# A change to a kernel

A Trainium2 kernel in Tile. Each change is traced through the code before it is run; then its result is given, and at the end why.

## The inputs

From the reference program:

~~~python
kernel_name = 'mk_flamingo_gated_d2_seqx_r4_61b352'
~~~

The reference program's inputs, by name, type and shape:

~~~text
x: float32 [4, 512, 512]
ctx_1024: float32 [4, 512, 256]
g_xattn: float32 [2]
g_ffn: float32 [2]
L0_xattn_Wq: float32 [128, 256]
L0_xattn_bq: float32 [128]
L0_xattn_Wk: float32 [128, 256]
L0_xattn_bk: float32 [128]
L0_ffn_pweight: float32 [512, 512, 4]
L0_ffn_nweight: float32 [512, 512, 4]
L0_ffn_exps: float32 [4]
L0_ffn_bexps: float32 [4]
L0_ffn_mask_weight: float32 [4]
L0_ffn_scale: float32 [1]
L0_ffn_pbias: float32 [512, 4]
L0_ffn_nbias: float32 [512, 4]
L0_ffn_biasscale: float32 [1]
L1_xattn_Wq: float32 [512, 2048]
L1_xattn_Wk: float32 [256, 2048]
L1_xattn_Wv: float32 [256, 2048]
L1_xattn_Wo: float32 [2048, 512]
L1_xattn_gq: float32 [128]
L1_xattn_gk: float32 [128]
L1_ffn_topk_idx: int32 [2, 256, 4]
L1_ffn_topk_weight: float32 [2, 256, 4]
L1_ffn_gate_weight: float32 [16, 352, 512]
L1_ffn_up_weight: float32 [16, 352, 512]
L1_ffn_down_weight: float32 [16, 512, 352]
~~~

## The kernel

This version passes the check below. Parts that the changes do not touch are left out, as marked.

~~~python
import heapq
from contextlib import ExitStack
import concourse.bass as bass
import concourse.tile as tile
from concourse import mybir
from concourse.masks import make_identity
from concourse._compat import with_exitstack
F32 = mybir.dt.float32
I32 = mybir.dt.int32
AF = mybir.ActivationFunctionType
ALU = mybir.AluOpType
AX = mybir.AxisListType
P = 128
NB = 4
S = 512
DM = 512
CD = 256
D = 128
H = 16
G = 2
NG = H // G
NE = 16
FF = 352
TOPK = 4
NBITS = 4
NC = S // P
KC = DM // P
CC = CD // P
FCH = [(0, 128), (128, 128), (256, 96)]
NSLOT = 2 * NE - 1
SPILL = 1
TB = 32
NT = P // TB
EPS = 1e-5
STEP = float(2**NBITS - 1)
MAGIC = 12582912.0
SMALL = {}
_at = 0
for _name, _n in (
    ("g_xattn", 2), ("g_ffn", 2), ("exps", NBITS), ("bexps", NBITS), ("mask", NBITS),
    ("scale", 1), ("biasscale", 1), ("bq", 1), ("bk", 1), ("gq", 1), ("gk", 1),
    ("pbias", KC * NBITS), ("nbias", KC * NBITS), ("topw", NC * TOPK),
):
    SMALL[_name] = (_at, _at + _n)
    _at += _n
NSMALL = _at
@with_exitstack
def tile_gated_decoder(
    ctx: ExitStack,
    tc: tile.TileContext,
    x_d: bass.AP,
    ctxT_d: bass.AP,
    small_d: bass.AP,
    topi_d: bass.AP,
    wq0_d: bass.AP,
    wk0_d: bass.AP,
    pw_d: bass.AP,
    nw_d: bass.AP,
    wq1_d: bass.AP,
    wk1_d: bass.AP,
    wv1_d: bass.AP,
    wo1_d: bass.AP,
    gate_d: bass.AP,
    up_d: bass.AP,
    down_d: bass.AP,
    out_d: bass.AP,
):
    nc = tc.nc
    const = ctx.enter_context(tc.tile_pool(name="const", bufs=1))
    work = ctx.enter_context(tc.tile_pool(name="work", bufs=2))
    tiny = ctx.enter_context(tc.tile_pool(name="tiny", bufs=8))
    psum = ctx.enter_context(tc.tile_pool(name="psum", bufs=2, space=bass.MemoryType.PSUM))
    dram = ctx.enter_context(tc.tile_pool(name="dram", bufs=1, space=bass.MemoryType.DRAM))
    layer0 = ExitStack()
    pool0 = layer0.enter_context(tc.tile_pool(name="layer0", bufs=2))
    def ps(tag, bufs):
        return psum.tile([P, 512], F32, tag=tag, bufs=bufs, name=tag)
    def ps_a():
        return ps("psA", 3)
    def ps_s():
        return ps("psS", 2)
    def ps_t():
        return ps("psT", 2)
    def ps_o():
        return ps("psO", 1)
    def big():
        return work.tile([P, 4, 512], F32, tag="big", bufs=2, name="big")
    def lnt():
        return work.tile([P, KC, S], F32, tag="lnT", bufs=2, name="lnT")
    def row(tag, bufs):
        return work.tile([P, 512], F32, tag=tag, bufs=bufs, name=tag)
    def col(n, tag):
        return tiny.tile([P, n], F32, tag=tag, name=tag)
    x_sb = const.tile([P, NB * NC, DM], F32, name="x_sb")
    ctxT_v = ctxT_d.rearrange("(c p) t -> p c t", p=P)
    x_v = x_d.rearrange("(t p) d -> p t d", p=P)
    out_v = out_d.rearrange("(t p) d -> p t d", p=P)
    ctxs = {}
    def load_ctx(b):
        t = work.tile([P, CC, S], F32, tag="ctx", name="ctx")
        for c in range(CC):
            nc.sync.dma_start(t[:, c, :], ctxT_v[:, c, b * S : (b + 1) * S])
        ctxs[b] = t
    def load_x(b):
        nc.sync.dma_start(x_sb[:, b * NC : (b + 1) * NC, :], x_v[:, b * NC : (b + 1) * NC, :])
    wq0 = const.tile([P, CC, D], F32, name="wq0")
    nc.sync.dma_start(wq0, wq0_d.rearrange("(c p) d -> p c d", p=P))
    load_ctx(0)
    wk0 = const.tile([P, CC, D], F32, name="wk0")
    nc.sync.dma_start(wk0, wk0_d.rearrange("(c p) d -> p c d", p=P))
    small = const.tile([P, NSMALL], F32, name="small")
    nc.sync.dma_start(small, small_d)
    load_x(0)
    load_ctx(1)
    topi = const.tile([P, NC * TOPK], I32, name="topi")
    ident = const.tile([P, P], F32, name="ident")
    make_identity(nc, ident)
    ones = const.tile([P, P], F32, name="ones")
    nc.gpsimd.memset(ones, 1.0)
    mhalf = const.tile([P, 16], F32, name="mhalf")
    nc.gpsimd.memset(mhalf, -0.5)
    same = const.tile([P, P], F32, name="same")
    nc.vector.tensor_reduce(
        same.rearrange("p (a r) -> p r a", r=TB)[:, :, 0],
        ident.rearrange("p (a r) -> p r a", r=TB), AX.X, ALU.add,
    )
    for a in range(1, P // TB):
        nc.vector.tensor_copy(same[:, a * TB : (a + 1) * TB], same[:, 0:TB])
    mine = const.tile([P, G * S // TB], F32, name="mine")
    nc.vector.tensor_reduce(
        mine[:, 0 : P // TB], ident.rearrange("p (a r) -> p a r", r=TB), AX.X, ALU.add
    )
    for c in range(1, G * NC):
        nc.vector.tensor_copy(mine[:, c * (P // TB) : (c + 1) * (P // TB)], mine[:, 0 : P // TB])
    def sm(name):
        lo, hi = SMALL[name]
        return small[:, lo:hi]
    tg = const.tile([P, 4], F32, name="tg")
    nc.scalar.activation(tg, small[:, 0:4], AF.Tanh)
    gqk = const.tile([P, 1], F32, name="gqk")
    nc.vector.tensor_scalar(gqk, sm("gq"), sm("gk"), float(D) ** -0.5, ALU.mult, ALU.mult)
    def rsqrt(out, v, n):
        nc.gpsimd.tensor_tensor(out, v, mhalf[:, :n], ALU.pow)
    def layernorm_rows(b):
        mv = tiny.tile([P, NC, 2], F32, tag="mv", name="mv")
        for c in range(NC):
            st = col(6, "st")
            nc.vector.bn_stats(st, x_sb[:, b * NC + c, :])
            nc.vector.bn_aggr(mv[:, c, :], st)
        ve = col(NC, "ve")
        nc.vector.tensor_scalar(ve, mv[:, :, 1], EPS, None, ALU.add)
        rs = col(NC, "rs")
        rsqrt(rs, ve, NC)
        return mv, rs
    def normalised(b, c, mv, rs):
        xn = row("xn", 2)
        nc.vector.tensor_scalar(
            xn, x_sb[:, b * NC + c, :], mv[:, c, 0:1], rs[:, c : c + 1], ALU.subtract, ALU.mult
        )
        return xn
    def layernorm_T(b):
        t = lnt()
        mv, rs = layernorm_rows(b)
        for c in range(NC):
            xn = normalised(b, c, mv, rs)
            pt = ps_t()
            for k in range(KC):
                nc.tensor.transpose(pt[:, k * P : (k + 1) * P], xn[:, k * P : (k + 1) * P], ident)
            nc.scalar.copy(
                t[:, :, c * P : (c + 1) * P], pt.rearrange("p (k q) -> p k q", k=KC)
            )
        return t
    def softmax(sc, scale=None):
        nmax = col(1, "nmax")
        nc.vector.tensor_reduce(nmax, sc, AX.X, ALU.max, negate=True)
        if scale is not None:
            sb = col(1, "sb")
            nc.vector.tensor_tensor(sb, nmax, scale, ALU.mult)
            nmax = sb
        e = row("prob", 3)
        den = col(1, "den")
        nc.scalar.activation(
            e, sc, AF.Exp, bias=nmax, scale=1.0 if scale is None else scale, accum_out=den
        )
        rden = col(1, "rden")
        nc.vector.reciprocal(rden, den)
        nc.vector.tensor_scalar(e, e, rden, None, ALU.mult)
        return e
    def transpose_probs(e, dst, c):
        pt = ps_t()
        for k in range(4):
            nc.tensor.transpose(pt[:, k * P : (k + 1) * P], e[:, k * P : (k + 1) * P], ident)
        src = pt.rearrange("p (k q) -> p k q", k=4)
        if c % 2:
            nc.scalar.copy(dst[:, :, c * P : (c + 1) * P], src)
        else:
            nc.vector.tensor_copy(dst[:, :, c * P : (c + 1) * P], src)
    def turn_probs(e, tP, c):
        nc.vector.transpose(tP[:, :, c, :], e.rearrange("p (j r) -> p j r", r=TB))
    def move_probs(tP):
        pT = work.tile([P, NT, NC, P], F32, tag="big", bufs=2, name="big")
        for g in range(NT):
            for t in range(NT):
                nc.sync.dma_start(
                    pT[t * TB : (t + 1) * TB, g].rearrange("r j q -> r (j q)"),
                    tP[g * TB : (g + 1) * TB, t * NC : (t + 1) * NC].rearrange("r j c q -> r (j c q)"),
                )
        return pT
    def add_to_x(t, src, gate):
        nc.vector.scalar_tensor_tensor(x_sb[:, t, :], src, gate, x_sb[:, t, :], ALU.mult, ALU.add)
    def l0_scores(b):
        qk = []
        for w, bias in ((wq0, sm("bq")), (wk0, sm("bk"))):
            pp = ps_a()
            for c in range(CC):
                nc.tensor.matmul(
                    pp, w[:, c, :], ctxs[b][:, c, :], start=(c == 0), stop=(c == CC - 1)
                )
            t = row("qT", 3)
            nc.scalar.activation(t, pp, AF.Identity, bias=bias)
            qk.append(t)
        es = []
        for c in range(NC):
            sc = ps_s()
            nc.tensor.matmul(sc, qk[0][:, c * P : (c + 1) * P], qk[1], start=True, stop=True)
            es.append(softmax(sc))
        return es
    def l0_apply(b, es):
        lx = layernorm_T(b)
        at = big()
        for c in range(NC):
            transpose_probs(es[c], at, c)
        for c in range(NC):
            pp = ps_a()
            for k in range(KC):
                nc.tensor.matmul(
                    pp, lx[:, k, c * P : (c + 1) * P], at[:, k, :], start=(k == 0), stop=(k == KC - 1)
                )
            add_to_x(b * NC + c, pp, tg[:, 0:1])
    em = const.tile([P, NBITS], F32, name="em")
    nc.scalar.activation(em, sm("mask"), AF.Tanh, scale=0.5)
    nc.vector.tensor_scalar(em, em, 1.0, 0.25, ALU.add, ALU.mult)
    nc.vector.tensor_tensor(em, em, sm("exps"), ALU.mult)
    nc.vector.tensor_scalar(em, em, sm("scale"), None, ALU.mult)
    w0 = work.tile([P, KC, DM], F32, tag="tP", bufs=2, name="w0")
    pw_v = pw_d.rearrange("(c p) n o -> c p n o", p=P)
    nw_v = nw_d.rearrange("(c p) n o -> c p n o", p=P)
    HB = NBITS // 2
    def load_bits(i):
        c, n = divmod(i, 2)
        pw = pool0.tile([P, HB, DM], F32, tag="pw", name="pw")
        nw = pool0.tile([P, HB, DM], F32, tag="nw", name="nw")
        nc.sync.dma_start(pw, pw_v[c, :, n * HB : (n + 1) * HB, :])
        nc.sync.dma_start(nw, nw_v[c, :, n * HB : (n + 1) * HB, :])
        return pw, nw
    def weigh_bits(i, pw, nw):
        c, n = divmod(i, 2)
        nc.scalar.activation(pw, pw, AF.Tanh, scale=0.5)
        nc.scalar.activation(nw, nw, AF.Tanh, scale=0.5)
        nc.gpsimd.tensor_tensor(pw, pw, nw, ALU.subtract)
        for j in range(HB):
            bit = n * HB + j
            e = em[:, bit : bit + 1]
            if bit == 0:
                nc.vector.tensor_scalar(w0[:, c, :], pw[:, j, :], e, None, ALU.mult)
            else:
                nc.vector.scalar_tensor_tensor(
                    w0[:, c, :], pw[:, j, :], e, w0[:, c, :], ALU.mult, ALU.add
                )
    bits = {0: load_bits(0)}
    load_x(1)
    bits[1] = load_bits(1)
    for b in range(2, NB):
        load_x(b)
    nc.sync.dma_start(topi, topi_d)
    es = l0_scores(0)
    for b in range(NB):
        load_ctx((b + 2) % NB)
        nxt = l0_scores(b + 1) if b + 1 < NB else None
        l0_apply(b, es)
        es = nxt
        for i in (2 * b, 2 * b + 1):
            weigh_bits(i, *bits[i])
            if i + 2 < 2 * KC:
                bits[i + 2] = load_bits(i + 2)
    def bcast(ap, shape):
        return ap.to_broadcast(shape)
    tw = const.tile([P, NC * TOPK], F32, name="tw")
    nc.vector.tensor_scalar(tw, sm("topw"), tg[:, 3:4], 0.5, ALU.mult, ALU.mult)
    posi = const.tile([P, TOPK, NC], I32, name="posi")
    rowi = const.tile([P, NSLOT], I32, name="rowi")
    wrow = const.tile([P, KC + len(FCH), NE], I32, name="wrow")
    over = const.tile([P, 1], I32, name="over")
    list_d = dram.tile([NSLOT * P, 1], I32, name="list_d")
    xn_d = dram.tile([S, DM], F32, name="xn_d")
    y_d = dram.tile([NSLOT * P, DM], F32, name="y_d")
    more_d = dram.tile([NSLOT * P, DM], F32, name="more_d")
    def route():
        def small_tile(shape, tag, dtype=F32):
            return pool0.tile(shape, dtype, tag=tag, bufs=1, name=tag)
        CE = [P, NC, NE]
        lower = small_tile([P, P], "lower")
        nc.gpsimd.affine_select(
            lower, ones, [[1, P]], ALU.is_gt, 0.0, base=0, channel_multiplier=-1
        )
        ei = small_tile([P, NE], "ei", I32)
        nc.gpsimd.iota(ei, [[1, NE]], base=0, channel_multiplier=0)
        ef = small_tile([P, NE], "ef")
        nc.vector.tensor_copy(ef, ei)
        toki = small_tile([P, NC], "toki", I32)
        nc.gpsimd.iota(toki, [[P, NC]], base=0, channel_multiplier=1)
        parti = small_tile([P, 1], "parti", I32)
        nc.gpsimd.iota(parti, [[0, 1]], base=0, channel_multiplier=1)
        partf = small_tile([P, 1], "partf")
        nc.vector.tensor_copy(partf, parti)
        zero = row("xg", 1)
        nc.gpsimd.memset(zero, 0.0)
        blank = y_d[(NE + SPILL) * P :, :].rearrange("(s p) d -> p s d", p=P)
        nc.gpsimd.dma_start(blank, zero.unsqueeze(1).broadcast_to([P, NSLOT - NE - SPILL, DM]))
        none = small_tile([P, NSLOT], "none", I32)
        nc.gpsimd.memset(none, 0)
        nc.gpsimd.dma_start(list_d.rearrange("(p b) o -> p (b o)", p=P), none)
        idx = small_tile([P, NC * TOPK], "idx")
# ... lines 324 to 369 left out
        nc.vector.tensor_tensor(jump, jump, isover, ALU.mult)
        nc.vector.tensor_tensor(jump, jump, blk, ALU.subtract)
        nc.vector.tensor_tensor(jump, jump, ef_b, ALU.add)
        pos = small_tile(CE, "pos")
        nc.vector.scalar_tensor_tensor(
            pos.rearrange("p c e -> p (c e)"), jump.rearrange("p c e -> p (c e)"), float(P),
            rank.rearrange("p c e -> p (c e)"), ALU.mult, ALU.add,
        )
        posf = small_tile([P, TOPK, NC], "posf")
        for k in range(TOPK):
            nc.vector.tensor_tensor(hit[:, k], hit[:, k], pos, ALU.mult)
            nc.vector.tensor_reduce(posf[:, k], hit[:, k], AX.X, ALU.add)
        nc.vector.tensor_copy(posi, posf)
        KE = [P, NE, NE]
        cmp = row("xgT", 1)[:, 0 : NE * NE].rearrange("p (k e) -> p k e", e=NE)
        nc.vector.tensor_tensor(
            cmp, upto.unsqueeze(1).broadcast_to(KE), ef.unsqueeze(2).broadcast_to(KE), ALU.is_le
        )
        oe = small_tile([P, NE], "oe")
        nc.vector.tensor_reduce(oe, cmp, AX.X, ALU.add)
        nc.vector.tensor_scalar(oe, oe, float(NE - 1), None, ALU.min)
        oer = small_tile([P, KC + len(FCH), NE], "oer")
        for k in range(KC + len(FCH)):
            size, at = (DM, k * P) if k < KC else (FF, (k - KC) * P)
            nc.vector.tensor_scalar(oer[:, k], oe, float(size), partf, ALU.mult, ALU.add)
            nc.vector.tensor_scalar(oer[:, k], oer[:, k], float(at), None, ALU.add)
        nc.vector.tensor_copy(wrow, oer)
        for k in range(TOPK):
            for c in range(NC):
                nc.gpsimd.indirect_dma_start(
                    out=list_d[:, :],
                    out_offset=bass.IndirectOffsetOnAxis(ap=posi[:, k, c : c + 1], axis=0),
                    in_=toki[:, c : c + 1],
                    in_offset=None,
                )
        nc.gpsimd.dma_start(rowi, list_d.rearrange("(b p) o -> p (b o)", p=P))
    db = const.tile([P, KC, NBITS], F32, name="db")
    dbf = db.rearrange("p c n -> p (c n)")
    nc.vector.tensor_tensor(dbf, sm("pbias"), sm("nbias"), ALU.subtract)
    bcol = const.tile([P, KC], F32, name="bcol")
    lo = SMALL["bexps"][0]
    nc.vector.tensor_scalar(bcol, db[:, :, 0], small[:, lo : lo + 1], None, ALU.mult)
    for n in range(1, NBITS):
        nc.vector.scalar_tensor_tensor(
            bcol, db[:, :, n], small[:, lo + n : lo + n + 1], bcol, ALU.mult, ALU.add
        )
    nc.vector.tensor_scalar(bcol, bcol, -1.0, 1.0, ALU.max, ALU.min)
    nc.vector.tensor_scalar(bcol, bcol, STEP, None, ALU.mult)
    nc.vector.tensor_scalar(bcol, bcol, MAGIC, None, ALU.add)
    nc.vector.tensor_scalar(bcol, bcol, MAGIC, None, ALU.subtract)
    nc.vector.tensor_scalar(bcol, bcol, 1.0 / STEP, sm("biasscale"), ALU.mult, ALU.mult)
    nc.vector.tensor_scalar(bcol, bcol, tg[:, 2:3], None, ALU.mult)
    pb = ps_o()
    for c in range(KC):
        bb = tiny.tile([P, P], F32, tag="bb", bufs=2, name="bb")
        nc.vector.tensor_scalar(bb, ones, bcol[:, c : c + 1], None, ALU.mult)
        nc.tensor.matmul(pb[:, c * P : (c + 1) * P], bb, ident, start=True, stop=True)
    brow = row("y", 2)
    nc.vector.tensor_copy(brow, pb)
    def linear(b, lx, chunks):
        for c in chunks:
            t = b * NC + c
            nc.gpsimd.tensor_tensor(x_sb[:, t, :], x_sb[:, t, :], brow, ALU.add)
            pp = ps_a()
            for k in range(KC):
                nc.tensor.matmul(
                    pp, lx[:, k, c * P : (c + 1) * P], w0[:, k, :], start=(k == 0), stop=(k == KC - 1)
                )
            add_to_x(t, pp, tg[:, 2:3])
    for b in range(NB - 1):
        if b == 2:
            route()
        if b < NB - 2:
            linear(b, layernorm_T(b), range(NC))
    lx1 = {}
    wq_v = wq1_d.rearrange("(c p) n -> p c n", p=P)
    wk_v = wk1_d.rearrange("(c p) n -> p c n", p=P)
    wv_v = wv1_d.rearrange("(c p) n -> p c n", p=P)
    wo_v = wo1_d.rearrange("(h p) n -> p h n", p=P)
    GD = G * D
    groups = [(b, g) for b in range(NB) for g in range(NG)]
    wq_of, wkv_of, wo_of = {}, {}, {}
    q_of, sq_of, rq_of, kn_of, k_of, v_of, o_of = {}, {}, {}, {}, {}, {}, {}
    turned, moved, ends = {}, {}, {}
    n_heads = G * len(groups)
    def cols(m):
        g = groups[m][1]
        return slice(g * GD, (g + 1) * GD)
    def load_wkv(m):
        t = work.tile([P, CC, 2, GD], F32, tag="wkv", name="wkv")
        nc.sync.dma_start(t[:, :, 0, :], wk_v[:, :, cols(m)])
        nc.sync.dma_start(t[:, :, 1, :], wv_v[:, :, cols(m)])
        wkv_of[m] = t
    def load_wq(m):
        t = work.tile([P, KC, GD], F32, tag="wq", name="wq")
        nc.sync.dma_start(t, wq_v[:, :, cols(m)])
        wq_of[m] = t
    def load_wo(m):
        g = groups[m][1]
        t = work.tile([P, G, DM], F32, tag="wo", name="wo")
        nc.sync.dma_start(t, wo_v[:, g * G : (g + 1) * G, :])
        wo_of[m] = t
    clock, pending, serial = [0], [], iter(range(1 << 30))
    def later(n, f):
        heapq.heappush(pending, (clock[0] + n, next(serial), f))
    def tick(n=1):
        clock[0] += n
        while pending and pending[0][0] <= clock[0]:
            heapq.heappop(pending)[2]()
    def keys_values(m, chunks):
        b, wkv = groups[m][0], wkv_of[m]
        if m not in v_of:
            kn_of[m] = work.tile([P, NC, GD], F32, tag="kn", bufs=1, name="kn")
            v_of[m] = work.tile([P, NC, GD], F32, tag="v", bufs=3, name="v")
        kn, v = kn_of[m], v_of[m]
        def copies(c, pp):
            nc.scalar.copy(kn[:, c, :], pp[:, 0:GD])
            nc.scalar.copy(v[:, c, :], pp[:, GD : 2 * GD])
        for c in chunks:
            pp = ps_a()
            for k in range(CC):
                nc.tensor.matmul(
                    pp,
                    ctxs[b][:, k, c * P : (c + 1) * P],
                    wkv[:, k, :, :].rearrange("p a n -> p (a n)"),
                    start=(k == 0),
                    stop=(k == CC - 1),
                )
                tick()
            later(1, lambda c=c, pp=pp: copies(c, pp))
        if chunks[-1] < NC - 1:
            return
        st = {}
        def squares():
            st["sq"] = work.tile([P, NC, GD], F32, tag="sq", bufs=1, name="ksq")
            nc.scalar.activation(st["sq"], kn, AF.Square)
        def scale():
            kss = col(NC * G, "kss")
            nc.vector.tensor_reduce(
                kss, st["sq"].rearrange("p c (h d) -> p (c h) d", h=G), AX.X, ALU.add
            )
            nc.vector.tensor_scalar(kss, kss, 1.0 / D, EPS, ALU.mult, ALU.add)
            rk = col(NC * G, "rk")
            rsqrt(rk, kss, NC * G)
            kn_v = kn.rearrange("p c (h d) -> p c h d", h=G)
# ... lines 515 to 519 left out
        def turn():
            st["tK"] = work.tile([P, NT, G, NC, TB], F32, tag="tK", bufs=1, name="tK")
            for c in range(NC):
                nc.vector.transpose(
                    st["tK"][:, :, :, c, :].rearrange("p j h q -> p h j q"),
                    kn[:, c, :].rearrange("p (h j r) -> p h j r", h=G, r=TB),
                )
        def put_out():
            st["k_d"] = dram.tile([NT, TB, NT, G * P], F32, tag="k_d", bufs=2, name="k_d")
            nc.scalar.dma_start(
                st["k_d"].rearrange("t r j q -> (t r) (j q)"),
                st["tK"].rearrange("p j h c q -> p (j h c q)"),
            )
        def take_in():
            kT = work.tile([P, NT, G, P], F32, tag="kT", name="kT")
            for j in range(NT):
                nc.scalar.dma_start(
                    kT[j * TB : (j + 1) * TB].rearrange("r t h q -> r t (h q)"),
                    st["k_d"][:, :, j, :].rearrange("t r q -> r t q"),
                )
            k_of[m] = kT
# ... lines 541 to 545 left out
    def queries(m, h):
        b, wq = groups[m][0], wq_of[m]
        if h == 0:
            sq_of[m] = work.tile([P, G, S], F32, tag="sq", bufs=1, name="sq")
            q_of[m] = []
        sq = sq_of[m]
        pp = ps_a()
        for k in range(KC):
            nc.tensor.matmul(
                pp, wq[:, k, h * D : (h + 1) * D], lx1[b][:, k, :], start=(k == 0), stop=(k == KC - 1)
            )
            tick()
        def copies():
            nc.scalar.activation(sq[:, h, :], pp, AF.Square)
            qT = row("qT", 3)
            nc.scalar.activation(qT, pp, AF.Identity, scale=gqk)
            q_of[m].append(qT)
        later(1, copies)
        if h < G - 1:
            return
        n = G * S // TB
        st = {}
        def part():
            st["part"] = col(n, "part")
            nc.vector.tensor_reduce(
                st["part"], sq.rearrange("p h (j r) -> p (h j) r", r=TB), AX.X, ALU.add,
                apply_transpose=True,
            )
        def total():
            st["pq"] = ps_t()
            nc.tensor.matmul(st["pq"][:, 0:n], same, st["part"], start=True, stop=True)
        def scale():
            own = col(n, "own")
            nc.vector.tensor_tensor(own, st["pq"][:, 0:n], mine, ALU.mult)
            v = col(G * NC, "qss")
            nc.vector.tensor_reduce(v, own.rearrange("p (c a) -> p c a", a=NT), AX.X, ALU.add)
            nc.vector.tensor_scalar(v, v, 1.0 / D, EPS, ALU.mult, ALU.add)
            rq_of[m] = col(G * NC, "rq")
            rsqrt(rq_of[m], v, G * NC)
        later(2, part)
        later(8, total)
        later(9, scale)
    def scores(i, c):
        m, h = divmod(i, G)
        sc = ps_s()
# ... lines 591 to 593 left out
        st = {}
        def top():
            scale = rq_of[m][:, h * NC + c : h * NC + c + 1]
            nmax = col(1, "nmax")
            nc.vector.tensor_reduce(nmax, sc, AX.X, ALU.max, negate=True)
            sb = col(1, "sb")
            nc.vector.tensor_tensor(sb, nmax, scale, ALU.mult)
            st["e"] = row("prob", 3)
            st["den"] = col(1, "den")
            e, x = st["e"], sc
            if i == n_heads - 1:
                e = e.rearrange("p (k t r) -> p k t r", k=NC, r=TB)
                x = sc.rearrange("p (t k r) -> p k t r", t=NT, r=TB)
            nc.scalar.activation(e, x, AF.Exp, bias=sb, scale=scale, accum_out=st["den"])
        def share():
            rden = col(1, "rden")
            nc.vector.reciprocal(rden, st["den"])
            nc.vector.tensor_scalar(st["e"], st["e"], rden, None, ALU.mult)
        def turn():
            if i == n_heads - 1:
                ends[c] = st["e"]
                return
            if c == 0:
                turned[i] = work.tile([P, S // TB, NC, TB], F32, tag="tP", bufs=2, name="tP")
            turn_probs(st["e"], turned[i], c)
            if c == NC - 1:
                moved[i] = move_probs(turned.pop(i))
# ... lines 621 to 624 left out
    def values(i):
        m, h = divmod(i, G)
        if h == 0:
            o_of[m] = work.tile([P, G, S], F32, tag="oT", name="oT")
        v, oT, pT = v_of[m], o_of[m], moved.pop(i)
        po = ps_o()
        for k in range(NC):
# ... lines 632 to 634 left out
            tick()
        def copy():
            nc.scalar.copy(
                oT[:, h, :].rearrange("p (c g r) -> p c g r", c=NC, r=TB),
                po.rearrange("p (g c r) -> p c g r", c=NC, r=TB),
            )
        later(0, copy)
    def end_turn(c):
        if c == 0:
            ends["pT"] = big()
        e, pt = ends.pop(c), ps_t()
        for k in range(NC):
            nc.tensor.transpose(pt[:, k * P : (k + 1) * P], e[:, k * P : (k + 1) * P], ident)
        tick(0.5)
        dst = ends["pT"][:, :, c * P : (c + 1) * P]
        copy = nc.scalar.copy if c % 2 else nc.vector.tensor_copy
        later(0, lambda: copy(dst, pt.rearrange("p (k q) -> p k q", k=NC)))
    def end_values(c):
        m, h = divmod(n_heads - 1, G)
        po = ps_a()
        for k in range(NC):
            nc.tensor.matmul(
                po[:, 0:P], v_of[m][:, k, h * D : (h + 1) * D],
                ends["pT"][:, k, c * P : (c + 1) * P], start=(k == 0), stop=(k == NC - 1),
            )
        tick(1)
        later(0, lambda: nc.scalar.copy(o_of[m][:, h, c * P : (c + 1) * P], po[:, 0:P]))
    def project(m, chunks):
        b, g = groups[m]
        oT, wo = o_of[m], wo_of[m]
        def add(t, pp):
            add_to_x(t, pp, tg[:, 1:2])
            if g == NG - 1 and b > 0:
                nc.sync.dma_start(out_v[:, t, :], x_sb[:, t, :])
# ... lines 669 to 679 left out
    def moe_rows():
        stats = {}
        def chunk(c):
            xn = normalised(0, c, *stats[0])
            later(1, lambda: nc.sync.dma_start(xn_d[c * P : (c + 1) * P, :], xn))
        return [lambda: stats.update({0: layernorm_rows(0)})] + [
            lambda c=c: chunk(c) for c in range(NC)
        ]
    def gather(out, table, k, s):
        nc.gpsimd.indirect_dma_start(
            out=out,
            out_offset=None,
            in_=table,
            in_offset=bass.IndirectOffsetOnAxis(
                ap=wrow[: out.shape[0], k, s - NE : s - NE + 1], axis=0
            ),
        )
    def load_hidden(s):
        gu = moe.tile([P, 2, KC, FF], F32, tag="gu", name="gu")
        if s < NE:
            nc.sync.dma_start(gu[:, 0], gate_d[s].rearrange("(c p) n -> p c n", p=P))
            nc.sync.dma_start(gu[:, 1], up_d[s].rearrange("(c p) n -> p c n", p=P))
        else:
            for k in range(KC):
                gather(gu[:, 0, k, :], gate_v, k, s)
                gather(gu[:, 1, k, :], up_v, k, s)
        blocks.setdefault(s, {})["gu"] = gu
    def load_down(s):
        dn = moe.tile([P, len(FCH), DM], F32, tag="dn", name="dn")
        if s < NE:
            nc.sync.dma_start(dn[:, 0:2, :], down_d[s, 0:256, :].rearrange("(c p) n -> p c n", p=P))
            nc.sync.dma_start(dn[:96, 2, :], down_d[s, 256:352, :])
        else:
            for f, (_, n) in enumerate(FCH):
                gather(dn[:n, f, :], down_v, KC + f, s)
        blocks.setdefault(s, {})["dn"] = dn
    def load_rows(s):
        xg = row("xg", 1)
        nc.gpsimd.indirect_dma_start(
            out=xg,
            out_offset=None,
            in_=xn_d[:, :],
            in_offset=bass.IndirectOffsetOnAxis(ap=rowi[:, s : s + 1], axis=0),
        )
        blocks.setdefault(s, {})["xg"] = xg
    def rows_T(st):
        pt = ps_t()
        for k in range(KC):
            nc.tensor.transpose(pt[:, k * P : (k + 1) * P], st["xg"][:, k * P : (k + 1) * P], ident)
        st["xgT"] = row("xgT", 1)
        nc.scalar.copy(st["xgT"], pt)
    def hidden(st, a):
        st[a] = ps_a()
        for k in range(KC):
            nc.tensor.matmul(
                st[a][:, :FF], st["xgT"][:, k * P : (k + 1) * P], st["gu"][:, a, k, :],
                start=(k == 0), stop=(k == KC - 1),
            )
            tick(0.7)
    def gate(st):
        hh = moe.tile([P, FF], F32, tag="hh", name="hh")
        nc.scalar.activation(hh, st[0][:, :FF], AF.Tanh, scale=0.5)
        nc.vector.scalar_tensor_tensor(hh, hh, 1.0, st[0][:, :FF], ALU.add, ALU.mult)
        st["hh"] = hh
    def gated(st):
        nc.vector.tensor_tensor(st["hh"], st["hh"], st[1][:, :FF], ALU.mult)
    def hidden_T(st):
        pt = ps_t()
        for f, (lo, n) in enumerate(FCH):
            nc.tensor.transpose(pt[:n, f * P : (f + 1) * P], st["hh"][:, lo : lo + n], ident)
        hT = moe.tile([P, len(FCH) * P], F32, tag="hT", name="hT")
        nc.scalar.copy(hT[:, 0 : 2 * P], pt[:, 0 : 2 * P])
        nc.scalar.copy(hT[:96, 2 * P :], pt[:96, 2 * P : 3 * P])
        st["hT"] = hT
    def down(st):
        st["py"] = ps_a()
        for f, (_, n) in enumerate(FCH):
            nc.tensor.matmul(
                st["py"], st["hT"][:n, f * P : (f + 1) * P], st["dn"][:n, f, :],
                start=(f == 0), stop=(f == len(FCH) - 1),
            )
            tick()
    def keep_rows(s, st, table):
        y = row("y", 2)
        nc.vector.tensor_copy(y, st["py"])
        nc.sync.dma_start(table[s * P : (s + 1) * P, :], y)
# ... lines 766 to 794 left out
    def rows_of(table, c, k):
        yg = row("y", 2)
        nc.gpsimd.indirect_dma_start(
            out=yg,
            out_offset=None,
            in_=table[:, :],
            in_offset=bass.IndirectOffsetOnAxis(ap=posi[:, k, c : c + 1], axis=0),
        )
        return yg
    def add_row(c, k):
        yg = rows_of(y_d, c, k)
        def add():
            add_to_x(c, yg, tw[:, c * TOPK + k : c * TOPK + k + 1])
            if k == TOPK - 1:
                nc.sync.dma_start(out_v[:, c, :], x_sb[:, c, :])
        later(10, add)
    n_over, blocks = [], {}
    def count_over():
        n_over.append(nc.values_load(over[0:1, 0:1], min_val=0, max_val=NE - 1))
    def block_work(s, then):
        st = lambda: blocks[s]
# ... lines 816 to 827 left out
    def next_rows(b):
        t = lnt()
        mv, rs = layernorm_rows(b)
        lx1[b] = t
        return [lambda c=c: rows_chunk(t, b, c, mv, rs) for c in range(NC)]
    def rows_chunk(t, b, c, mv, rs):
        xn = normalised(b, c, mv, rs)
        pt = ps_t()
        def turn():
            for k in range(KC):
                nc.tensor.transpose(pt[:, k * P : (k + 1) * P], xn[:, k * P : (k + 1) * P], ident)
        later(3, turn)
        later(4, lambda: nc.scalar.copy(
            t[:, :, c * P : (c + 1) * P], pt.rearrange("p (k q) -> p k q", k=KC)
        ))
    extra = {}
    def put(i, quarter, *fs):
        extra.setdefault((i, quarter), []).extend(fs)
    first = (NG + 3) * G
    last = first + 2 * (NE + SPILL)
    order = list(range(NE, NE + SPILL)) + list(range(NE))
# ... lines 849 to 853 left out
    for j, s in enumerate(order):
        for (i, quarter), fs in block_work(s, order[j + 1] if s != order[-1] else None).items():
            put(first + 2 * j + i, quarter, *fs)
    put(last, 3, count_over)
    for c in range(NC):
        for k in range(TOPK):
            put(last + 1 + c, k, lambda c=c, k=k: add_row(c, k))
    for b in range(1, NB):
        i = (b - 1) * NG * G + NG
        chunks = []
        put(i, 3, lambda b=b, chunks=chunks: chunks.extend(next_rows(b)))
        for c in range(NC):
            put(i + 1 + c, 3, lambda c=c, chunks=chunks: chunks[c]())
        if b > 1:
            put(i, 3, lambda b=b: load_ctx(b))
    n, M = G * len(groups), len(groups)
    lxs = [layernorm_T(b) for b in (NB - 2, NB - 1)]
    load_wkv(0)
    load_wq(0)
    load_wkv(1)
    load_wq(1)
    load_wo(0)
    load_wo(1)
    keys_values(0, [0, 1, 2, 3])
    tick(30)
    linear(NB - 2, lxs[0], range(NC))
    lx1[0] = layernorm_T(0)
    keys_values(1, [0, 1, 2, 3])
    tick(30)
    queries(0, 0)
    queries(0, 1)
    tick(30)
    layer0.close()
    moe = ctx.enter_context(tc.tile_pool(name="moe", bufs=1))
    for c in range(NC):
        put(0, c, lambda c=c: linear(NB - 1, lxs[1], [c]))
        put(0, c, lambda: tick(KC))
    def step(i):
        m, h = divmod(i, G)
        pieces = [[], [], [], []]
        if i >= G:
            pieces[0 if i == n - 1 else 2].append(lambda: values(i - G))
        elif h > 0:
            pieces[3].append(lambda: tick(8))
        if i == n - 1:
            pieces[1].append(lambda: project(m - 1, [0, 1]))
            pieces[2] += [lambda: project(m - 1, [2, 3]), lambda: end_turn(0)]
            pieces[3] += [lambda: values(i - 1), lambda: end_turn(1)]
# ... lines 902 to 905 left out
        if h == 0:
            if 0 < m < M - 1:
                pieces[0].append(lambda: keys_values(m + 1, [0, 1]))
                pieces[1].append(lambda: keys_values(m + 1, [2, 3]))
            if m + 2 < M:
                pieces[3].append(lambda: load_wkv(m + 2))
            if m >= 2:
                pieces[3].append(lambda: project(m - 2, [2, 3]))
            if 2 <= m < M:
                pieces[3].append(lambda: later(4, lambda: load_wo(m)))
        elif i < n - 1:
            if m + 1 < M:
# ... lines 918 to 921 left out
            if m >= 1:
                pieces[3].append(lambda: project(m - 1, [0, 1] if m < M else [0, 1, 2, 3]))
        for quarter in range(4):
            if i < n:
                scores(i, quarter)
            for f in pieces[quarter] + extra.get((i, quarter), []):
                f()
    with tc.manual_schedule():
        for i in range(n):
            step(i)
        tick(20)
    spill()
def _arrange(inputs):
    import numpy as np
    a = {k: np.asarray(v) for k, v in inputs.items()}
    def all_partitions(v):
        return np.broadcast_to(v.reshape(1, -1), (P, v.size))
    def on_partitions(v, chunks):
        return v.reshape(chunks, P, -1).transpose(1, 0, 2).reshape(P, -1)
    rep = {
        "g_xattn": a["g_xattn"], "g_ffn": a["g_ffn"], "exps": a["L0_ffn_exps"],
        "bexps": a["L0_ffn_bexps"], "mask": a["L0_ffn_mask_weight"], "scale": a["L0_ffn_scale"],
        "biasscale": a["L0_ffn_biasscale"],
    }
    parts = {k: all_partitions(v) for k, v in rep.items()}
    parts["bq"] = a["L0_xattn_bq"].reshape(P, 1)
    parts["bk"] = a["L0_xattn_bk"].reshape(P, 1)
    parts["gq"] = a["L1_xattn_gq"].reshape(P, 1)
    parts["gk"] = a["L1_xattn_gk"].reshape(P, 1)
    parts["pbias"] = on_partitions(a["L0_ffn_pbias"], KC)
    parts["nbias"] = on_partitions(a["L0_ffn_nbias"], KC)
    parts["topw"] = on_partitions(a["L1_ffn_topk_weight"].reshape(NC * P, TOPK), NC)
    arrays = {
        "x": a["x"].reshape(NB * S, DM),
        "ctxT": a["ctx_1024"].reshape(NB * S, CD).T,
        "small": np.concatenate([parts[k] for k in SMALL], axis=1),
        "topi": on_partitions(a["L1_ffn_topk_idx"].reshape(NC * P, TOPK), NC),
        "wq0": a["L0_xattn_Wq"].T,
        "wk0": a["L0_xattn_Wk"].T,
        "pw": a["L0_ffn_pweight"].transpose(1, 2, 0),
        "nw": a["L0_ffn_nweight"].transpose(1, 2, 0),
        "wq1": a["L1_xattn_Wq"],
        "wk1": a["L1_xattn_Wk"],
# ... lines 965 to 971 left out
def kernel(**inputs):
# ... lines 973 to 976 left out
    for name, a in _arrange(inputs).items():
        arrays[f"in_{name}_dram"] = a
        args.append(
            nc.dram_tensor(
# ... lines 981 to 983 left out
    args.append(nc.dram_tensor("out_0_dram", (NB * S, DM), F32, kind="ExternalOutput").ap())
    with tile.TileContext(nc) as tc:
        tile_gated_decoder(tc, *args)
    r = _run(nc, [arrays], core_ids=[0])
    return r.results[0]["out_0_dram"].reshape(NB, S, DM)
~~~

## The check

Each version is built for the chip and then run in the instruction-level simulator with its race detector on. The run must end, and the outputs must be finite and agree with the reference within bounds. A version can fail by a data race, a semaphore race, a deadlock, NaN or inf, wrong values, a read of memory that it has not written, or a refusal by the build. The simulator fills memory that was never written with NaN and refuses most reads of bytes that still belong to an earlier tile. Tile gives a tile its slot at its first write; tiles of one tag take their slots in the order in which the code first writes them, while other ready work may be reordered; a deadlock over slots is found when the kernel is built.

## Change 1, to the kernel above

~~~diff
--- before.py
+++ after.py
@@ -49,6 +49,7 @@
     ctx: ExitStack,
     tc: tile.TileContext,
     x_d: bass.AP,
+    xT_d: bass.AP,
     ctxT_d: bass.AP,
     small_d: bass.AP,
     topi_d: bass.AP,
@@ -93,6 +94,7 @@
         return tiny.tile([P, n], F32, tag=tag, name=tag)
     x_sb = const.tile([P, NB * NC, DM], F32, name="x_sb")
     ctxT_v = ctxT_d.rearrange("(c p) t -> p c t", p=P)
+    xT_v = xT_d.rearrange("(c p) t -> p c t", p=P)
     x_v = x_d.rearrange("(t p) d -> p t d", p=P)
     out_v = out_d.rearrange("(t p) d -> p t d", p=P)
     ctxs = {}
@@ -101,17 +103,36 @@
         for c in range(CC):
             nc.sync.dma_start(t[:, c, :], ctxT_v[:, c, b * S : (b + 1) * S])
         ctxs[b] = t
+    xTs = {}
+    def load_xT(b):
+        xTs[b] = lnt()
+        nc.sync.dma_start(xTs[b], xT_v[:, :, b * S : (b + 1) * S])
     def load_x(b):
         nc.sync.dma_start(x_sb[:, b * NC : (b + 1) * NC, :], x_v[:, b * NC : (b + 1) * NC, :])
-    wq0 = const.tile([P, CC, D], F32, name="wq0")
+    wk_v = wk1_d.rearrange("(c p) n -> p c n", p=P)
+    wv_v = wv1_d.rearrange("(c p) n -> p c n", p=P)
+    GD = G * D
+    groups = [(b, g) for b in range(NB) for g in range(NG)]
+    wkv_of = {}
+    def cols(m):
+        g = groups[m][1]
+        return slice(g * GD, (g + 1) * GD)
+    def load_wkv(m):
+        t = work.tile([P, CC, 2, GD], F32, tag="wkv", name="wkv")
+        nc.sync.dma_start(t[:, :, 0, :], wk_v[:, :, cols(m)])
+        nc.sync.dma_start(t[:, :, 1, :], wv_v[:, :, cols(m)])
+        wkv_of[m] = t
+    wqk0 = work.tile([P, G, DM], F32, tag="wo", name="wqk0")
+    wq0, wk0 = (wqk0[:, a, 0 : CC * D].rearrange("p (c d) -> p c d", c=CC) for a in (0, 1))
     nc.sync.dma_start(wq0, wq0_d.rearrange("(c p) d -> p c d", p=P))
     load_ctx(0)
-    wk0 = const.tile([P, CC, D], F32, name="wk0")
     nc.sync.dma_start(wk0, wk0_d.rearrange("(c p) d -> p c d", p=P))
     small = const.tile([P, NSMALL], F32, name="small")
     nc.sync.dma_start(small, small_d)
+    load_wkv(0)
+    load_xT(0)
+    load_ctx(1)
     load_x(0)
-    load_ctx(1)
     topi = const.tile([P, NC * TOPK], I32, name="topi")
     ident = const.tile([P, P], F32, name="ident")
     make_identity(nc, ident)
@@ -208,35 +229,83 @@
         return pT
     def add_to_x(t, src, gate):
         nc.vector.scalar_tensor_tensor(x_sb[:, t, :], src, gate, x_sb[:, t, :], ALU.mult, ALU.add)
-    def l0_scores(b):
-        qk = []
-        for w, bias in ((wq0, sm("bq")), (wk0, sm("bk"))):
-            pp = ps_a()
-            for c in range(CC):
-                nc.tensor.matmul(
-                    pp, w[:, c, :], ctxs[b][:, c, :], start=(c == 0), stop=(c == CC - 1)
-                )
-            t = row("qT", 3)
-            nc.scalar.activation(t, pp, AF.Identity, bias=bias)
-            qk.append(t)
-        es = []
-        for c in range(NC):
-            sc = ps_s()
-            nc.tensor.matmul(sc, qk[0][:, c * P : (c + 1) * P], qk[1], start=True, stop=True)
-            es.append(softmax(sc))
-        return es
-    def l0_apply(b, es):
-        lx = layernorm_T(b)
-        at = big()
-        for c in range(NC):
-            transpose_probs(es[c], at, c)
-        for c in range(NC):
-            pp = ps_a()
-            for k in range(KC):
-                nc.tensor.matmul(
-                    pp, lx[:, k, c * P : (c + 1) * P], at[:, k, :], start=(k == 0), stop=(k == KC - 1)
-                )
-            add_to_x(b * NC + c, pp, tg[:, 0:1])
+    clock, pending, serial = [0], [], iter(range(1 << 30))
+    def later(n, f):
+        heapq.heappush(pending, (clock[0] + n, next(serial), f))
+    def tick(n=1):
+        clock[0] += n
+        while pending and pending[0][0] <= clock[0]:
+            heapq.heappop(pending)[2]()
+    qk0, es0, at0, gate0 = {}, {}, {}, {}
+    def l0_heads(b, a):
+        pp = ps_a()
+        for c in range(CC):
+            nc.tensor.matmul(
+                pp, (wq0, wk0)[a][:, c, :], ctxs[b][:, c, :], start=(c == 0), stop=(c == CC - 1)
+            )
+            tick()
+        qk0[b, a] = t = row("qT", 3)
+        later(0, lambda: nc.scalar.activation(t, pp, AF.Identity, bias=sm(("bq", "bk")[a])))
+    def l0_score(b, c):
+        sc = ps_s()
+        nc.tensor.matmul(sc, qk0[b, 0][:, c * P : (c + 1) * P], qk0[b, 1], start=True, stop=True)
+        tick()
+        den = col(1, "den")
+        def top():
+            nmax = col(1, "nmax")
+            nc.vector.tensor_reduce(nmax, sc, AX.X, ALU.max, negate=True)
+            es0[b, c] = row("prob", 3)
+            nc.scalar.activation(es0[b, c], sc, AF.Exp, bias=nmax, accum_out=den)
+        def share():
+            rden = col(1, "rden")
+            nc.vector.reciprocal(rden, den)
+            nc.vector.tensor_scalar(es0[b, c], es0[b, c], rden, None, ALU.mult)
+        later(0, top)
+        later(2, share)
+    def l0_turn(b, c):
+        if c == 0:
+            at0[b] = big()
+        e, pt = es0.pop((b, c)), ps_t()
+        for k in range(KC):
+            nc.tensor.transpose(pt[:, k * P : (k + 1) * P], e[:, k * P : (k + 1) * P], ident)
+        tick(0.5)
+        dst = at0[b][:, :, c * P : (c + 1) * P]
+        copy = nc.scalar.copy if c % 2 else nc.vector.tensor_copy
+        later(0, lambda: copy(dst, pt.rearrange("p (k q) -> p k q", k=KC)))
+    def l0_stats(b):
+        mv = tiny.tile([P, NC, 2], F32, tag="mv", name="mv")
+        def chunk(c):
+            st = col(6, "st")
+            nc.vector.bn_stats(st, x_sb[:, b * NC + c, :])
+            nc.vector.bn_aggr(mv[:, c, :], st)
+            if c < NC - 1:
+                return
+            ve = col(NC, "ve")
+            nc.vector.tensor_scalar(ve, mv[:, :, 1], EPS, None, ALU.add)
+            rs = col(NC, "rs")
+            rsqrt(rs, ve, NC)
+            later(3, lambda: gates(rs))
+        def gates(rs):
+            gate0[b] = gr = col(NC, "gr")
+            nc.vector.tensor_scalar(gr, rs, tg[:, 0:1], None, ALU.mult)
+            gm = col(NC, "gm")
+            nc.vector.scalar_tensor_tensor(gm, mv[:, :, 0], -1.0, gr, ALU.mult, ALU.mult)
+            for c in range(NC):
+                x_c = x_sb[:, b * NC + c, :]
+                later(c, lambda x_c=x_c, c=c: nc.scalar.activation(
+                    x_c, x_c, AF.Identity, bias=gm[:, c : c + 1]
+                ))
+        return [lambda c=c: chunk(c) for c in range(NC)]
+    def l0_apply(b, c, amid):
+        pp = ps_a()
+        for k in range(KC):
+            if k == KC // 2:
+                amid()
+            nc.tensor.matmul(
+                pp, xTs[b][:, k, c * P : (c + 1) * P], at0[b][:, k, :], start=(k == 0), stop=(k == KC - 1)
+            )
+            tick()
+        later(1, lambda: add_to_x(b * NC + c, pp, gate0[b][:, c : c + 1]))
     em = const.tile([P, NBITS], F32, name="em")
     nc.scalar.activation(em, sm("mask"), AF.Tanh, scale=0.5)
     nc.vector.tensor_scalar(em, em, 1.0, 0.25, ALU.add, ALU.mult)
@@ -253,12 +322,10 @@
         nc.sync.dma_start(pw, pw_v[c, :, n * HB : (n + 1) * HB, :])
         nc.sync.dma_start(nw, nw_v[c, :, n * HB : (n + 1) * HB, :])
         return pw, nw
-    def weigh_bits(i, pw, nw):
+    def weigh_bits(i):
         c, n = divmod(i, 2)
-        nc.scalar.activation(pw, pw, AF.Tanh, scale=0.5)
-        nc.scalar.activation(nw, nw, AF.Tanh, scale=0.5)
-        nc.gpsimd.tensor_tensor(pw, pw, nw, ALU.subtract)
-        for j in range(HB):
+        pw, nw = bits[i]
+        def add(j):
             bit = n * HB + j
             e = em[:, bit : bit + 1]
             if bit == 0:
@@ -267,22 +334,60 @@
                 nc.vector.scalar_tensor_tensor(
                     w0[:, c, :], pw[:, j, :], e, w0[:, c, :], ALU.mult, ALU.add
                 )
-    bits = {0: load_bits(0)}
-    load_x(1)
-    bits[1] = load_bits(1)
-    for b in range(2, NB):
-        load_x(b)
-    nc.sync.dma_start(topi, topi_d)
-    es = l0_scores(0)
-    for b in range(NB):
-        load_ctx((b + 2) % NB)
-        nxt = l0_scores(b + 1) if b + 1 < NB else None
-        l0_apply(b, es)
-        es = nxt
-        for i in (2 * b, 2 * b + 1):
-            weigh_bits(i, *bits[i])
+        def more():
             if i + 2 < 2 * KC:
                 bits[i + 2] = load_bits(i + 2)
+        later(0, lambda: nc.scalar.activation(pw, pw, AF.Tanh, scale=0.5))
+        later(3, lambda: nc.scalar.activation(nw, nw, AF.Tanh, scale=0.5))
+        later(4, lambda: nc.gpsimd.tensor_tensor(pw, pw, nw, ALU.subtract))
+        later(10, lambda: add(0))
+        later(12, lambda: add(1))
+        later(13, more)
+    bits = {0: load_bits(0)}
+    load_xT(1)
+    def layer0_attention():
+        load_wkv(1)
+        load_x(1)
+        bits[1] = load_bits(1)
+        load_x(2)
+        load_x(3)
+        nc.sync.dma_start(topi, topi_d)
+        stats = l0_stats(0)
+        l0_heads(0, 0)
+        l0_heads(0, 1)
+        for c in range(NC):
+            keys_values(0, [c])
+            l0_score(0, c)
+            later(4, stats[c])
+            if c > 1:
+                l0_turn(0, c - 2)
+        l0_heads(1, 0)
+        l0_turn(0, 2)
+        l0_heads(1, 1)
+        load_ctx(3)
+        l0_turn(0, 3)
+        keys_values(1, [0, 1, 2, 3])
+        load_ctx(2)
+        for b in range(NB):
+            stats = l0_stats(b + 1) if b + 1 < NB else None
+            for c in range(NC):
+                if c % 2 == 0:
+                    weigh_bits(2 * b + c // 2)
+                l0_apply(b, c, lambda: l0_score(b + 1, c) if b + 1 < NB else None)
+                if b + 1 == NB:
+                    continue
+                later(2, stats[c])
+                if c > 0:
+                    l0_turn(b + 1, c - 1)
+            if b + 2 < NB:
+                load_xT(b + 2)
+                l0_heads(b + 2, 0)
+            if b + 1 < NB:
+                l0_turn(b + 1, NC - 1)
+            if b + 2 < NB:
+                l0_heads(b + 2, 1)
+                load_ctx(b)
+        tick(20)
     def bcast(ap, shape):
         return ap.to_broadcast(shape)
     tw = const.tile([P, NC * TOPK], F32, name="tw")
@@ -403,63 +508,49 @@
                     in_offset=None,
                 )
         nc.gpsimd.dma_start(rowi, list_d.rearrange("(b p) o -> p (b o)", p=P))
-    db = const.tile([P, KC, NBITS], F32, name="db")
-    dbf = db.rearrange("p c n -> p (c n)")
-    nc.vector.tensor_tensor(dbf, sm("pbias"), sm("nbias"), ALU.subtract)
-    bcol = const.tile([P, KC], F32, name="bcol")
-    lo = SMALL["bexps"][0]
-    nc.vector.tensor_scalar(bcol, db[:, :, 0], small[:, lo : lo + 1], None, ALU.mult)
-    for n in range(1, NBITS):
-        nc.vector.scalar_tensor_tensor(
-            bcol, db[:, :, n], small[:, lo + n : lo + n + 1], bcol, ALU.mult, ALU.add
-        )
-    nc.vector.tensor_scalar(bcol, bcol, -1.0, 1.0, ALU.max, ALU.min)
-    nc.vector.tensor_scalar(bcol, bcol, STEP, None, ALU.mult)
-    nc.vector.tensor_scalar(bcol, bcol, MAGIC, None, ALU.add)
-    nc.vector.tensor_scalar(bcol, bcol, MAGIC, None, ALU.subtract)
-    nc.vector.tensor_scalar(bcol, bcol, 1.0 / STEP, sm("biasscale"), ALU.mult, ALU.mult)
-    nc.vector.tensor_scalar(bcol, bcol, tg[:, 2:3], None, ALU.mult)
-    pb = ps_o()
-    for c in range(KC):
-        bb = tiny.tile([P, P], F32, tag="bb", bufs=2, name="bb")
-        nc.vector.tensor_scalar(bb, ones, bcol[:, c : c + 1], None, ALU.mult)
-        nc.tensor.matmul(pb[:, c * P : (c + 1) * P], bb, ident, start=True, stop=True)
-    brow = row("y", 2)
-    nc.vector.tensor_copy(brow, pb)
+    def bias_row():
+        db = const.tile([P, KC, NBITS], F32, name="db")
+        dbf = db.rearrange("p c n -> p (c n)")
+        nc.vector.tensor_tensor(dbf, sm("pbias"), sm("nbias"), ALU.subtract)
+        bcol = const.tile([P, KC], F32, name="bcol")
+        lo = SMALL["bexps"][0]
+        nc.vector.tensor_scalar(bcol, db[:, :, 0], small[:, lo : lo + 1], None, ALU.mult)
+        for n in range(1, NBITS):
+            nc.vector.scalar_tensor_tensor(
+                bcol, db[:, :, n], small[:, lo + n : lo + n + 1], bcol, ALU.mult, ALU.add
+            )
+        nc.vector.tensor_scalar(bcol, bcol, -1.0, 1.0, ALU.max, ALU.min)
+        nc.vector.tensor_scalar(bcol, bcol, STEP, None, ALU.mult)
+        nc.vector.tensor_scalar(bcol, bcol, MAGIC, None, ALU.add)
+        nc.vector.tensor_scalar(bcol, bcol, MAGIC, None, ALU.subtract)
+        nc.vector.tensor_scalar(bcol, bcol, 1.0 / STEP, sm("biasscale"), ALU.mult, ALU.mult)
+        nc.vector.tensor_scalar(bcol, bcol, tg[:, 2:3], None, ALU.mult)
+        pb = ps_o()
+        for c in range(KC):
+            bb = tiny.tile([P, P], F32, tag="bb", bufs=2, name="bb")
+            nc.vector.tensor_scalar(bb, ones, bcol[:, c : c + 1], None, ALU.mult)
+            nc.tensor.matmul(pb[:, c * P : (c + 1) * P], bb, ident, start=True, stop=True)
+        brow = row("y", 2)
+        nc.vector.tensor_copy(brow, pb)
+        return brow
+    brow = []
     def linear(b, lx, chunks):
         for c in chunks:
             t = b * NC + c
-            nc.gpsimd.tensor_tensor(x_sb[:, t, :], x_sb[:, t, :], brow, ALU.add)
+            nc.gpsimd.tensor_tensor(x_sb[:, t, :], x_sb[:, t, :], brow[0], ALU.add)
             pp = ps_a()
             for k in range(KC):
                 nc.tensor.matmul(
                     pp, lx[:, k, c * P : (c + 1) * P], w0[:, k, :], start=(k == 0), stop=(k == KC - 1)
                 )
             add_to_x(t, pp, tg[:, 2:3])
-    for b in range(NB - 1):
-        if b == 2:
-            route()
-        if b < NB - 2:
-            linear(b, layernorm_T(b), range(NC))
     lx1 = {}
     wq_v = wq1_d.rearrange("(c p) n -> p c n", p=P)
-    wk_v = wk1_d.rearrange("(c p) n -> p c n", p=P)
-    wv_v = wv1_d.rearrange("(c p) n -> p c n", p=P)
     wo_v = wo1_d.rearrange("(h p) n -> p h n", p=P)
-    GD = G * D
-    groups = [(b, g) for b in range(NB) for g in range(NG)]
-    wq_of, wkv_of, wo_of = {}, {}, {}
+    wq_of, wo_of = {}, {}
     q_of, sq_of, rq_of, kn_of, k_of, v_of, o_of = {}, {}, {}, {}, {}, {}, {}
     turned, moved, ends = {}, {}, {}
     n_heads = G * len(groups)
-    def cols(m):
-        g = groups[m][1]
-        return slice(g * GD, (g + 1) * GD)
-    def load_wkv(m):
-        t = work.tile([P, CC, 2, GD], F32, tag="wkv", name="wkv")
-        nc.sync.dma_start(t[:, :, 0, :], wk_v[:, :, cols(m)])
-        nc.sync.dma_start(t[:, :, 1, :], wv_v[:, :, cols(m)])
-        wkv_of[m] = t
     def load_wq(m):
         t = work.tile([P, KC, GD], F32, tag="wq", name="wq")
         nc.sync.dma_start(t, wq_v[:, :, cols(m)])
@@ -469,13 +560,6 @@
         t = work.tile([P, G, DM], F32, tag="wo", name="wo")
         nc.sync.dma_start(t, wo_v[:, g * G : (g + 1) * G, :])
         wo_of[m] = t
-    clock, pending, serial = [0], [], iter(range(1 << 30))
-    def later(n, f):
-        heapq.heappush(pending, (clock[0] + n, next(serial), f))
-    def tick(n=1):
-        clock[0] += n
-        while pending and pending[0][0] <= clock[0]:
-            heapq.heappop(pending)[2]()
     def keys_values(m, chunks):
         b, wkv = groups[m][0], wkv_of[m]
         if m not in v_of:
@@ -867,19 +951,19 @@
         if b > 1:
             put(i, 3, lambda b=b: load_ctx(b))
     n, M = G * len(groups), len(groups)
+    with tc.manual_schedule():
+        layer0_attention()
+    brow.append(bias_row())
+    for b in range(NB - 2):
+        linear(b, layernorm_T(b), range(NC))
+    route()
     lxs = [layernorm_T(b) for b in (NB - 2, NB - 1)]
-    load_wkv(0)
     load_wq(0)
-    load_wkv(1)
     load_wq(1)
     load_wo(0)
     load_wo(1)
-    keys_values(0, [0, 1, 2, 3])
-    tick(30)
     linear(NB - 2, lxs[0], range(NC))
     lx1[0] = layernorm_T(0)
-    keys_values(1, [0, 1, 2, 3])
-    tick(30)
     queries(0, 0)
     queries(0, 1)
     tick(30)
@@ -953,6 +1037,7 @@
     parts["topw"] = on_partitions(a["L1_ffn_topk_weight"].reshape(NC * P, TOPK), NC)
     arrays = {
         "x": a["x"].reshape(NB * S, DM),
+        "xT": a["x"].reshape(NB * S, DM).T,
         "ctxT": a["ctx_1024"].reshape(NB * S, CD).T,
         "small": np.concatenate([parts[k] for k in SMALL], axis=1),
         "topi": on_partitions(a["L1_ffn_topk_idx"].reshape(NC * P, TOPK), NC),
~~~

### Trace

1. The hunks in order.
- Signature, `xT_v`, `_arrange`: new DRAM input `xT`, placed second in both.
- `load_xT`: tag `lnT` (2 slots), [P, 4, 512].
- `load_wkv`, `groups`, `cols` move up; `wq0`/`wk0` become views of `wqk0` in tag `wo` (2 slots).
- Load order on the sync queue changes; `load_ctx(1)` goes before `load_x(0)`.
- `later`/`tick` move up. `l0_scores`/`l0_apply` become `l0_heads` (psA, `qT`), `l0_score` (psS, `prob`), `l0_turn` (psT, `big`), `l0_stats` (`mv`, `gr`, `gm`), `l0_apply` (psA).
- `weigh_bits` is split into delayed pieces.
- `layer0_attention` runs under `tc.manual_schedule()`, with `keys_values(0)` and `keys_values(1)` inside.
- `bias_row` becomes a function and `brow` a list; `linear` and `route` are called later.

2. Operands of the views. `wqk0[:, a, 0 : CC * D]` is 256 floats, split into c=2, d=128, which is what `w[:, c, :]` had. `load_wo(1)` is the third tile of `wo` and follows the last `l0_heads` in the code. `xT` rearranged by "(c p) t -> p c t" puts channel k*128+p at `[p, k, t]`, the layout that `layernorm_T` gave. Argument order x, xT, ctxT matches the dict order.

3. Does the algebra hold without a normalised x? The old product is the sum over keys of (x-mu)*rs*P. Each row of P sums to 1, so it equals rs*(xP) - rs*mu. `gr` = rs*tg and `gm` = -mu*gr; the activation adds `gm` and `add_to_x` adds `gr`*pp. The activation and the add on x_sb are both additions, so either order serves. Closed by `scalar_tensor_tensor(gm, mv[:, :, 0], -1.0, gr, ...)`.

4. Is `gate0[b]` set before the add reads it? For b=0, let T be the clock after `l0_score(0,3)`. `stats[3]` is due at T+4, reached at the second tick of `l0_heads(1,1)` or before; `gates` comes 3 later, inside the eight ticks of `keys_values(1)`. For b=3, let T be the clock after `l0_apply(2,3)`: two turns give T+1, k=0 gives T+2 (`stats[3]` runs, `gates` due T+5), k=3 gives T+5 (`gates` runs). The add is due at T+6. In time by one tick.

5. `bits`. Iterations b=0 and b=1 take 5+5.5*3+4.5 = 26 ticks each, b=2 takes 22. With b=0 starting at 0: `weigh_bits(0)` at 0 sets `bits[2]` at 13; `weigh_bits(1)` at 10.5 sets `bits[3]` at 23.5; (2) at 26, (3) at 36.5 give `bits[4]` at 39 and `bits[5]` at 49.5; (4) at 52, (5) at 62.5 give `bits[6]` at 65 and `bits[7]` at 75.5. `weigh_bits(6)` is at 74, (7) at 82. Each key exists when read, and the last add, at 94, is reached by the final `tick(20)` from 90.

6. Slots. `prob` (3): (0,0) is transposed by `l0_turn(0,0)` before `top` of (0,3) writes. `qT` (3): the fourth tile is written after `l0_score(0,3)`. `lnT` (2): `load_xT(b + 2)` follows all matmuls of `xTs[b]`. `ctx` (2): `load_ctx(3)` is issued while ctx 0 is still to be read by `keys_values(1)`, but ctx 1's last reader, `l0_heads(1,1)`, is already emitted, so one slot is free if any free slot may be taken. `kn` (1): the first copy of group 1 comes 9.5 ticks after group 0's chain is scheduled; its offsets are in the left-out end of `keys_values`, so this stays open.

7. Are the heads' `qT` tiles written before `l0_score` reads them? The activation is pushed by `later(0, ...)` after the loop's last tick, so it needs one more tick. `l0_heads(0,1)` is followed by `keys_values(0,[0])`, with two ticks; `l0_heads(1,1)` by `l0_turn(0,3)`; `l0_heads(b+2,1)` by the k=0 and k=1 ticks of the next apply, before `amid()` at k=2. Written in each case.

8. The same question for `at0`: is every chunk copied before `l0_apply` reads it? `l0_turn` ends with `tick(0.5)` and then `later(0, lambda: copy(dst, ...))`. The push only enters the heap; the copy is emitted at the next tick of someone else. `l0_apply` reads `at0[b][:, k, :]`, all 512 columns, and its first `tick()` stands after the k=0 matmul.
- b=0: `l0_turn(0,3)` is followed by `keys_values(1, ...)`, eight ticks. Written.
- b=1: `l0_turn(1,3)` is followed by `l0_heads(2,1)`, two ticks. Written.
- b=2: `l0_turn(2,3)` is followed by `l0_heads(3,1)`. Written.
- b=3: at the end of iteration b=2, `l0_turn(3,2)` runs, then `if b + 2 < NB` is 4 < 4, false, so no heads. `l0_turn(3,3)` runs: its `tick(0.5)` emits the copy of chunk 2, then the copy of chunk 3 is pushed. The second `if b + 2 < NB` is false. Iteration b=3: `stats` is None; `weigh_bits(6)` makes only `later` pushes and no tick; `l0_apply(3,0)` has k=0, so no `amid()`, and emits the matmul that reads `at0[3][:, 0, 0:512]`.

9. What do columns 384:512 of `at0[3]` hold then? The only writer is the pending copy `dst = at0[3][:, :, 384:512]`. It is emitted at the tick after this matmul. Tile can only order a read after a write already recorded; this write comes later, so it becomes a write after the read. `at0[3]` is the fourth tile of `big`, in a slot that an earlier `at0` tile filled. Those bytes therefore still belong to the earlier tile. No other path writes them. The k=1 matmul follows the copy and reads good data; only k=0 of chunk c=0 is hit.

10. Could the manual order be rearranged so that the copy goes first? No edge copy-to-matmul exists, because the matmul is traced first; any order that respects the recorded dependency keeps the read ahead of the write.

11. Remaining places. psA: a head's pp is evacuated at the next tick and an apply's pp one tick later, within 3 slots. psT: turn (3,2) and (3,3) hold two tiles, both drained. `brow.append(bias_row())` precedes `linear`. `route()` follows the linears of b=0 and b=1 as before.

12. Weighing. The `kn` offsets are unseen and could only matter as a build deadlock. The printed fault is certain on every schedule: the first matmul of `l0_apply(3,0)` reads a quarter of its moving operand before its tile has written it. The simulator should refuse that read as bytes of an earlier tile.

Verdict before the run: it reads memory that it has not written, or goes out of bounds (chance of passing: 4 in 100).

### Result

The version read memory that it had not written, or went out of bounds.

~~~text
RuntimeError: Attempt to read data for sbuf tensor big_686 (id: 158) accessed memory that's potentially conflicting with
  - big_380 (line 88, id: 88)
~~~

## Trying a fix

Steps 8 and 9 hold: the reader of `big_686` (id 158) is likely `l0_apply(3, 0)` at k=0, and `big_380` (id 88, line 88) the earlier `at0` tile in that slot. The repair must emit the copy of `l0_turn(3, 3)` before that matmul, leaving other offsets alone.

~~~diff
--- before.py
+++ after.py
@@ -385,4 +385,5 @@
             if b + 1 < NB:
                 l0_turn(b + 1, NC - 1)
+                tick(0)
             if b + 2 < NB:
                 l0_heads(b + 2, 1)
~~~

`tick(0)` pops what is already due, so the copy of chunk 3 is recorded before `l0_apply` reads `at0[b + 1]`. The clock does not move, so `gate0[3]`, `bits` and the slot order keep their timing; for b=0 and b=1 the copy only comes before the next heads. The build already passed its slot check. What remains is a later fault hidden by this one, in values or a race, which seems unlikely. Chance of passing: 88 in 100.

The patched version passed the check.

The run confirms that emitting the last pending copy before `l0_apply(3, 0)` removes the refused read; the patched version was not run on a chip. The patch cures the fault. `tick(0)` leaves the clock alone and emits only that copy, which already came before the next activation on the scalar engine, so no part of the change is given up. A `tick(0)` after the push in `l0_turn` would also serve, though no run tested it.

## Why change 1 failed

Tile orders two conflicting accesses as they are traced. By the check's text, most reads of bytes in a slot that the new tile has not written are refused while they still belong to an earlier tile, and the matmul's read here was. Before the change `transpose_probs` called its copies directly, ahead of the matmuls of `l0_apply`, so no later tick was needed. A chip (not run) would be harmed by the failing version, since the copy is ordered after this read and the matmul sums stale probabilities.

The trace in hindsight. The trace's verdict was right. Steps 8 and 9 decided it. The recounts hold: 26, 26 and 22 ticks, `bits[7]` at 75.5 against its read at 82, `gates` at T+5 against the add at T+6, and 9.5 ticks for `kn`. Step 6 left `kn` open on left-out lines and the `ctx` slot on how a free slot is chosen. The failure came at a simulated read, so the build had found no deadlock there; the patched version keeps both and shows them harmless for the check. No second fault showed.

To carry over. When emission is deferred through `later` and `tick`, find for each pushed write the tick that emits it before its first reader, above all in the last iterations where guarded calls that supplied ticks drop out.
